# A change to a kernel

A Trainium2 kernel in raw Bass. Each change is traced through the code before it is run; then its result is given, and at the end why.

## The inputs

From the reference program:

~~~python
kernel_name = 'mk_seq_preln_d2_jaxref_r8_4417a1'
~~~

The reference program's inputs, by name, type and shape:

~~~text
L0_attn_x: float32 [2, 1024, 128]
L0_attn_ln1_g: float32 [2, 128]
L0_attn_ln1_b: float32 [2, 128]
L0_attn_ln2_g: float32 [2, 128]
L0_attn_ln2_b: float32 [2, 128]
L0_attn_wq: float32 [2, 128, 128]
L0_attn_bq: float32 [2, 128]
L0_attn_wk: float32 [2, 128, 128]
L0_attn_bk: float32 [2, 128]
L0_attn_wv: float32 [2, 128, 128]
L0_attn_bv: float32 [2, 128]
L0_attn_wo: float32 [2, 128, 128]
L0_attn_w1: float32 [2, 128, 512]
L0_attn_b1: float32 [2, 512]
L0_attn_w2: float32 [2, 512, 128]
L0_ffn_wqkv: float32 [2, 128, 1536]
L0_ffn_q_scale: float32 [2, 64]
L0_ffn_k_scale: float32 [2, 64]
L0_ffn_wo: float32 [2, 512, 128]
L0_ffn_ln_g: float32 [2, 128]
L0_ffn_ln_b: float32 [2, 128]
L0_ffn_w1: float32 [2, 128, 682]
L0_ffn_b1: float32 [2, 682]
L0_ffn_w2: float32 [2, 341, 128]
L0_ffn_b2: float32 [2, 128]
L1_attn_qkv_w: float32 [128, 384]
L1_attn_qkv_b: float32 [384]
L1_attn_rq_w: float32 [128, 32]
L1_attn_rq_b: float32 [32]
L1_attn_rkv_w: float32 [128, 64]
L1_attn_rkv_b: float32 [64]
L1_attn_rout_w: float32 [32, 128]
L1_attn_rout_b: float32 [128]
L1_attn_out_w: float32 [128, 128]
L1_attn_out_b: float32 [128]
L1_attn_gl_w: float32 [8, 1]
L1_attn_gr_w: float32 [8, 1]
L1_ffn_Wr: float32 [128, 64]
L1_ffn_br: float32 [64]
L1_ffn_Wup: float32 [64, 128, 32]
L1_ffn_bup: float32 [64, 32]
L1_ffn_Wgate: float32 [64, 128, 32]
L1_ffn_bgate: float32 [64, 32]
L1_ffn_Wdown: float32 [64, 32, 128]
L1_ffn_bdown: float32 [64, 128]
~~~

## The kernel

This version passes the check below. Parts that the changes do not touch are left out, as marked.

~~~python
from collections import namedtuple
from contextlib import ExitStack
import numpy as np
import concourse.bass as bass
from concourse import mybir
P = 128
T = 2048
SEQ = 1024
NB = T // SEQ
NT = T // P
TPS = SEQ // P
CH = 512
NCH = T // CH
# ... lines 14 to 20 left out
E = 64
EH = 32
# ... lines 23 to 25 left out
EBLK = E * EH // P
# ... lines 27 to 35 left out
ds = bass.ds
def build(nc, a, out):
    ctx = ExitStack()
    with ctx, nc.allow_non_contiguous_dma(reason="biases as columns, one element per partition"):
# ... lines 40 to 44 left out
        def sems(phase, names, stack=ctx):
            if (phase, stack) not in groups:
                groups[phase, stack] = [stack.enter_context(nc.semaphore(f"{phase}_{n}")) for n in names.split()]
            return groups[phase, stack]
        def clear(group):
            nums = sorted(s.num for s in group)
            first = nums[0]
            for n, after in zip(nums, nums[1:] + [None]):
                if after != n + 1:
                    nc.gpsimd.sem_clear(range(first, n + 1))
                    first = after
        def chain(eng, sem, base=0):
# ... lines 57 to 62 left out
        psb = ctx.enter_context(nc.psum_tensor("psb", [P, 8, CH], F32))
        X = sb("X", [P, T])
        H = sb("H", [P, T])
        XL = sb("XL", [P, T])
# ... lines 67 to 73 left out
        bank = [psb[:, i, :] for i in range(8)]
        def cs(c):
            return slice(c * CH, (c + 1) * CH)
# ... lines 77 to 257 left out
        def full_attention(tag, QH, QL, KH, KL, V, scale, result, bias, loads):
            KB = SEQ // P
            units = [(n, h) for n in range(NT) for h in range(2)]
# ... lines 261 to 386 left out
        def window_attention(tag, Q, K, V, VS, masks, prs, pt, scale, weights, dst, first):
# ... lines 388 to 393 left out
            with ExitStack() as st:
# ... lines 395 to 403 left out
                with nc.Block() as block:
# ... lines 405 to 416 left out
                    def _(pe):
# ... lines 418 to 459 left out
                        def project(c):
                            pe.wait_ge(exped, NG - 1 + c // 2)
                            pe.wait_ge(normed, 4 * c + 4)
# ... lines 463 to 479 left out
                    def _(dve):
# ... lines 481 to 487 left out
                        def invert(n):
# ... lines 489 to 491 left out
                            dve.reciprocal(rs[:, n % 2, :], su[:, n % 2, :]).then_inc(inverted, 1)
# ... lines 493 to 497 left out
                        def put(n):
# ... lines 499 to 501 left out
                            dve.tensor_copy(Q[:, j, t:t + CH], bank[6 + n % 2]).then_inc(normed, 1)
# ... lines 503 to 523 left out
                    def _(act):
                        def exp(n):
# ... lines 526 to 528 left out
                            if n >= 2:
                                act.wait_ge(inverted, n - 1)
# ... lines 531 to 534 left out
                        def keep(n):
# ... lines 536 to 538 left out
                            act.activation(pt[:, n % 2, 0:4, :], bank[4].rearrange("p (w n) -> p w n", n=P), ACT.Copy).then_inc(kept_a, 1)
# ... lines 540 to 546 left out
        def local_maxima(tag, Q, KM, masks, ends, first, MT):
            NG = 2 * NT
            g = scored, maxed, split, turned, moved, cleared = sems("maxima", "scored maxed split turned moved cleared")
            with ExitStack() as st:
                mx = sb(f"{tag}_mx", [P, NT, 4, 4], stack=st)
                parts = sb(f"{tag}_parts", [P, 2, 4, 8, 4], BF16, stack=st)
                rest = sb(f"{tag}_rest", [P, 2, 4, 4], stack=st)
# ... lines 554 to 637 left out
        def local_attention(tag, K, QM, VM, MT, masks, minus, ident2, halves, scale, result, bias, acc, ahead):
            NG = 2 * NT
            NP = 2
            g = scored, exped, mixed, cleared, added, parted, joined, swapped, biased, inverted, normed, pooled = sems(
                "local", "scored exped mixed cleared added parted joined swapped biased inverted normed pooled")
            with ExitStack() as st:
# ... lines 644 to 650 left out
                with nc.Block() as block:
                    @block.gpsimd
                    def _(pool):
                        pool.memset(acc, 0.0).then_inc(cleared, 1)
                        for n in range(NT):
# ... lines 656 to 659 left out
                            for i in range(2):
                                if n or i:
                                    pool.wait_ge(joined, 2 * n + i)
                                pool.tensor_tensor(m, x, halves[:, 2 * i:2 * i + 2].unsqueeze(2).broadcast_to([P, 2, P]), ALU.mult).then_inc(parted, 1)
                                pool.wait_ge(parted, 2 * n + i + 1)
                                if n >= 2:
                                    pool.wait_ge(normed, n - 1)
# ... lines 667 to 726 left out
                    def _(dve):
# ... lines 728 to 735 left out
                        def norm(n):
                            own, total = (both[:, n % 2, i, :] for i in range(2))
                            dve.wait_ge(joined, 2 * n + 2)
                            if n:
                                dve.wait_ge(normed, n)
# ... lines 741 to 744 left out
                            dve.reciprocal(sums[:], sums[:]).then_inc(inverted, 1)
                            dve.wait_ge(inverted, n + 1)
                            dve.tensor_tensor(result[:, n * P:(n + 1) * P], own, sums[:], ALU.mult).then_inc(normed, 1)
# ... lines 748 to 772 left out
        def issue(sp, sem, parts):
            for d, s in parts:
                sp.dma_start(d, s).then_inc(sem, 16)
            return 16 * len(parts)
# ... lines 777 to 810 left out
        with ExitStack() as st:
# ... lines 812 to 834 left out
            layer_norm("n0", X, H, loads=lambda sp, sem: issue(sp, sem, attention_weights(0) + [(rot[:], a["c_rot"])]))
            for l in range(LAYERS):
                with ExitStack() as sa:
# ... lines 838 to 844 left out
                    g = loaded, q_rdy, k_rdy, q_out, k_out, q_upper, k_upper, q_rest, k_rest, v_rdy, v_out = sems(
                        "A1", "loaded q_rdy k_rdy q_out k_out q_upper k_upper q_rest k_rest v_rdy v_out", st)
                    with ExitStack() as sc:
                        qf = sb("A_qf", [P, 2, CH], stack=sc)
                        kf = sb("A_kf", [P, 2, CH], stack=sc)
                        def fetch(sp):
                            sp.wait_ge(loaded, issue(sp, loaded, ffn_weights(l)))
                        def multiply(pe, ready, distribute):
                            for c in range(NCH):
                                pe.wait_ge(ready, c + 1)
                                for h in range(HEADS):
# ... lines 856 to 858 left out
                                    pe.matmul(bank[h], wq[:, h, :, :].rearrange("p i d -> p (i d)"), XL[:, cs(c)], start=True, stop=True).then_inc(q_rdy, 1)
                                    if c:
                                        pe.wait_ge(k_out, n - 1)
                                    pe.matmul(bank[2 + h], wk[:, h, :, :].rearrange("p i d -> p (i d)"), XL[:, cs(c)], start=True, stop=True).then_inc(k_rdy, 1)
# ... lines 863 to 868 left out
                        def combine(dve, scale):
                            def rest(n):
# ... lines 871 to 873 left out
                            for c in range(NCH):
                                o = (c * CH) % SEQ
                                for h in range(HEADS):
# ... lines 877 to 881 left out
                                    dve.scalar_tensor_tensor(out=qf[:, h, :], in0=bank[h], scalar=bq[:, h:h + 1],
                                                             in1=rot[:, o:o + CH], op0=ALU.add, op1=ALU.mult).then_inc(q_out, 1)
                                    dve.wait_ge(k_rdy, n + 1)
                                    dve.scalar_tensor_tensor(out=kf[:, h, :], in0=bank[2 + h], scalar=bk[:, h:h + 1],
                                                             in1=rot[:, o:o + CH], op0=ALU.add, op1=ALU.mult).then_inc(k_out, 1)
# ... lines 887 to 896 left out
                        def activate(act, finish):
                            finish(0)
                            finish(1)
                            for c in range(NCH):
                                for h in range(HEADS):
                                    n = 2 * c + h
                                    act.wait_ge(q_out, n + 1)
                                    act.activation(QH[:, h, cs(c)], qf[:, h, :], ACT.Copy).then_inc(q_upper, 1)
                                    act.wait_ge(k_out, n + 1)
                                    act.activation(KH[:, h, cs(c)], kf[:, h, :], ACT.Copy).then_inc(k_upper, 1)
# ... lines 907 to 909 left out
                                act.activation(V3[:, c * 8:(c + 1) * 8, :], bank[4 + c].rearrange("p (g w) -> p g w", w=DH),
                                               ACT.Copy).then_inc(v_out, 1)
                        layer_norm("n1", H, XL, g1[:, 0:1], b1n[:, 0:1],
                                   then=Stage(g, fetch, side, multiply, activate, combine))
                    full_attention("A2", QH, QL, KH, KL, V3, DH ** -0.5, att, bv[:, 0:1],
                                   lambda sp, sem: issue(sp, sem, table_parts(0) + window_weights(0) + [
                                       (mask[:].bitcast(U16), a["c_window"].rearrange("p (v n) -> p v n", v=2))]))
                    project_add("A3", [wo[:]], [att], H)
                g = loaded, hid_rdy, sloped, sig_rdy, hid_out, sum_rdy, added, tabled = sems("A4", "loaded hid_rdy sloped sig_rdy hid_out sum_rdy added tabled", st)
                with ExitStack() as sa:
                    sg = sb("A_sg", [P, 2, CH], stack=sa)
                    hb = sb("A_hb", [P, 2, CH], stack=sa)
                    def fetch(sp):
                        if l + 1 < LAYERS:
                            sp.wait_ge(loaded, issue(sp, loaded, attention_weights(l + 1)))
                    def side(pool):
                        rope_tables(pool, tabled)
                    def multiply(pe, ready, distribute):
                        def down(u):
                            c, j = divmod(u, 4)
                            pe.wait_ge(hid_out, u + 1)
                            last = pe.matmul(bank[4 + c], w2[:, j, :], hb[:, u % 2, :], start=(j == 0), stop=(j == 3))
                            last.then_inc(sum_rdy, 1)
                        for u in range(4 * NCH):
# ... lines 934 to 938 left out
                            pe.matmul(bank[u % 4], w1[:, j * P:(j + 1) * P], XL[:, cs(c)], start=True, stop=True).then_inc(hid_rdy, 1)
# ... lines 940 to 980 left out
        with ExitStack() as st:
            layer_norm("n3", X, H, add=H, shifted=XL)
            for l in range(LAYERS):
                with ExitStack() as sa:
# ... lines 985 to 988 left out
                    g = (loaded, zeroed, staged, made, squared, v_kept, summed, rooted, inv, roped, unit, turned, q_kept, k_kept,
                         dstep, v_moved) = sems("F1", "loaded zeroed staged made squared v_kept summed rooted inv roped unit "
                                                "turned q_kept k_kept dstep v_moved", st)
                    with ExitStack() as sc:
# ... lines 993 to 1009 left out
                        def side(pool):
# ... lines 1011 to 1014 left out
                            def finish(n, o, first):
# ... lines 1016 to 1019 left out
                                pool.tensor_tensor(rs[:, o, :].rearrange("p (h d) -> p h d", d=DH), rs[:, o, :].rearrange("p (h d) -> p h d", d=DH),
                                                   rn[:, o, :].unsqueeze(2).broadcast_to([P, 2 * HEADS, DH]), ALU.mult).then_inc(unit, 1)
# ... lines 1022 to 1063 left out
                        def combine(dve):
                            def rope(n, o, first):
# ... lines 1066 to 1084 left out
                                dve.reciprocal(rn[:, o, :], rn[:, o, :]).then_inc(inv, 1)
# ... lines 1086 to 1090 left out
                        def activate(act, exp):
                            def stage(n, o):
                                act.activation(hst[:, o, :], hs[:, ds(n * P, P)], ACT.Copy).then_inc(staged, 1)
                            def tile(n, o, first, last):
# ... lines 1095 to 1098 left out
                                act.activation(V[:, ds(n, 1), :, :].rearrange("p o h d -> p (o h d)"), bank[4], ACT.Copy).then_inc(v_kept, 1)
# ... lines 1100 to 1103 left out
                            def keep(n):
                                act.wait_ge(turned, n + 1)
                                act.activation(QT[:, :, ds(n * P, P)], bank[5].rearrange("p (j n) -> p j n", n=P), ACT.Copy).then_inc(q_kept, 1)
                                act.activation(KT[:, :, ds(P + n * P, P)], bank[6].rearrange("p (j n) -> p j n", n=P), ACT.Copy).then_inc(k_kept, 1)
# ... lines 1108 to 1129 left out
                g = loaded, drawn, a_rdy, g_rdy, gelu_rdy, hid_out, sum_rdy, added, tabled = sems(
                    "F4", "loaded drawn a_rdy g_rdy gelu_rdy hid_out sum_rdy added tabled", st)
                more = l + 1 < LAYERS
                if not more:
# ... lines 1134 to 1144 left out
                    rows = sb("G_rows", [P, 8], stack=gst)
# ... lines 1146 to 1167 left out
                with ExitStack() as sa:
                    gl = sb("F_gl", [P, 2, CH], stack=sa)
                    hb = sb("F_hb", [P, 2, CH], stack=sa)
                    NJ = len(FFN_BLOCKS)
                    NU = NCH * NJ
                    def fetch(sp):
                        if more:
                            issue(sp, drawn, table_parts(l + 1))
                            sp.wait_ge(loaded, issue(sp, loaded, window_weights(l + 1)))
                        else:
                            sp.wait_ge(loaded, issue(sp, loaded, g_weights()))
# ... lines 1179 to 1193 left out
                    def multiply(pe, ready, distribute):
                        def down(u):
                            c, j = divmod(u, NJ)
                            m = FFN_BLOCKS[j][1]
                            pe.wait_ge(hid_out, u + 1)
                            pe.matmul(bank[4 + c], F_w2[0:m, j, :], hb[0:m, u % 2, :], start=(j == 0), stop=(j == NJ - 1)).then_inc(sum_rdy, 1)
                        for u in range(NU):
# ... lines 1201 to 1206 left out
                            pe.matmul(psb[0:m, 2 * (u % 2), :], F_w1[:, FFN_HID + o:FFN_HID + o + m], XL[:, cs(c)], start=True, stop=True).then_inc(g_rdy, 1)
                            pe.matmul(psb[0:m, 2 * (u % 2) + 1, :], F_w1[:, o:o + m], XL[:, cs(c)], start=True, stop=True).then_inc(a_rdy, 1)
# ... lines 1209 to 1259 left out
        LH = 4
        LD = LH * DH
        LT = H
        with ExitStack() as st:
            with ExitStack() as sa:
# ... lines 1265 to 1270 left out
                g = loaded, qk_rdy, q_out, k_out, v_rdy, v_out, masked = sems("G1", "loaded qk_rdy q_out k_out v_rdy v_out masked", st)
# ... lines 1272 to 1277 left out
                def multiply(pe, ready, distribute):
                    for c in range(NCH):
                        o = 3 * (c % 2)
                        pe.wait_ge(ready, c + 1)
                        for i, out_ in enumerate((q_out, k_out)):
                            if c >= 2:
                                pe.wait_ge(out_, c - 1)
                            pe.matmul(bank[o + i], wqkv[:, i * P:(i + 1) * P], XL[:, cs(c)], start=True, stop=True).then_inc(qk_rdy, 1)
# ... lines 1286 to 1307 left out
                def activate(act, finish):
                    for c in range(NCH):
# ... lines 1310 to 1315 left out
                        for j in range(4):
                            own = VM[:, 4 * c + j, :].rearrange("p (h n) -> p h n", h=4)[:, :, 0:P].rearrange("p h (q n) -> p h q n", q=4)[:, :, :, 0:DH]
                            act.activation(own, psb[:, o + 2, j * P:(j + 1) * P].rearrange("p (q h d) -> p h q d", q=4, h=4), ACT.Copy).then_inc(v_out, 1)
# ... lines 1319 to 1337 left out
            g = (rq_rdy, proj, rq_out, keyed, valued, scored, maxed, split, turned, moved, rescored, exped, mixed,
                 inverted, normed, emptied) = sems(
                "G3", "rq_rdy proj rq_out keyed valued scored maxed split turned moved rescored exped mixed "
                "inverted normed emptied", st)
            with ExitStack() as sa, nc.Block() as block:
# ... lines 1343 to 1348 left out
                rest = sb("G_lrest", [P, 2, NT, LH], stack=sa)
# ... lines 1350 to 1359 left out
                def _(dve):
# ... lines 1361 to 1363 left out
                    dve.tensor_tensor(rkz[:, :, :, :], rk[:, :].rearrange("p (b l) -> p b l", b=NB).unsqueeze(2).broadcast_to([P, NB, LH, LAT]),
                                      rows[:, 0:LH].unsqueeze(1).unsqueeze(3).broadcast_to([P, NB, LH, LAT]), ALU.mult).then_inc(keyed, 1)
                    dve.wait_ge(proj, 2)
                    dve.tensor_tensor(rvz[:, :, :, :], psb[:, 6, 0:NB * LD].rearrange("p (b n) -> p b n", b=NB).unsqueeze(2).broadcast_to([P, NB, 2, LD]),
                                      own[:, :, :].unsqueeze(1).broadcast_to([P, NB, 2, LD]), ALU.mult).then_inc(valued, 1)
# ... lines 1369 to 1379 left out
                    dve.tensor_copy(parts[:, :, 2, :], rest[:, 1, :, :]).then_inc(split, 1)
# ... lines 1381 to 1385 left out
                    dve.reciprocal(inv[:], bank[1]).then_inc(inverted, 1)
                    dve.wait_ge(inverted, 1)
                    dve.tensor_tensor(LO[:], bank[0], inv[:], ALU.mult).then_inc(normed, 1)
                    dve.wait_ge(normed, 1)
                    dve.tensor_scalar(LO[:], LO[:], brkv[:, 1:2], None, ALU.add).then_inc(normed, 1)
                    dve.wait_ge(normed, 2)
# ... lines 1392 to 1460 left out
            g = rem_rdy, rem, gate_rdy, gate, diff, prod, mixd, out_rdy, added = sems("G4", "rem_rdy rem gate_rdy gate diff prod mixd out_rdy added", st)
# ... lines 1462 to 1515 left out
        PAIRS = EBLK // 2
        with ExitStack() as st:
            wr = sb("M_wr", [P, E], stack=st)
            br = sb("M_br", [P, E], stack=st)
# ... lines 1520 to 1525 left out
            rden = sb("M_rden", [P, 2 * NT], stack=st)
            wd = sb("M_wd", [P, 2, P], stack=st)
            sel = sb("M_sel", [P, 2, P], stack=st)
            def up_weights(b, o):
                return [(wu[:, o, :].rearrange("p (e h) -> p e h", h=EH), a["L1_ffn_Wup"][ds(4 * b, 4)].rearrange("e d h -> d e h")),
                        (wg[:, o, :].rearrange("p (e h) -> p e h", h=EH), a["L1_ffn_Wgate"][ds(4 * b, 4)].rearrange("e d h -> d e h")),
                        (bu[:, o:o + 1], a["L1_ffn_bup"].rearrange("e (h o) -> (e h) o", o=1)[ds(b * P, P), :]),
                        (bg[:, o:o + 1], a["L1_ffn_bgate"].rearrange("e (h o) -> (e h) o", o=1)[ds(b * P, P), :])]
            def down_weights(b, o):
                return [(wd[:, o, :], a["L1_ffn_Wdown"][ds(4 * b, 4)].rearrange("e h d -> (e h) d")),
                        (sel[:, o, :], a["c_select"][:, ds(b * P, P)])]
            def issue(sp, sem, parts):
                for d, s in parts:
                    sp.dma_start(d, s).then_inc(sem, 16)
                return 16 * len(parts)
            layer_norm("n6", X, XL, loads=lambda sp, sem: issue(
                sp, sem, [(wr[:], a["L1_ffn_Wr"]), (br[:], a["L1_ffn_br"].rearrange("(o e) -> o e", o=1).broadcast_to([P, E])),
                          (qi[:], a["c_ranks"].rearrange("p (o n) -> p o n", o=2)), (tri[:], a["c_before"])] + up_weights(0, 0) + up_weights(1, 1)))
            hall = sb("M_hall", [P, EBLK * T], stack=st)
            SAB = sb("M_SAB", [P, 2, SEQ], stack=st)
            FSF = SAB[0:E, :, :].rearrange("p a n -> p (a n)")
# ... lines 1547 to 1558 stand in the diff
                while k:
                    half_steps.append((p, k))
                    k //= 2
                p *= 2
            NHS = len(half_steps)
            ends_to = np.cumsum([0] + [int(k != p) for p, k in half_steps]).tolist()
            full_steps, k = [], SEQ // 2
            while k >= GROUP:
# ... lines 1567 to 1578 left out
            NU = EBLK * NCH
            TAIL = 5
            SLOTS = 12
# ... lines 1582 to 1585 left out
            with ExitStack() as sa, nc.Block() as block:
                ST = sb("M_ST", [P, SEQ], stack=sa)
                FAB = sb("M_FAB", [P, 3, SEQ], stack=sa)
                raw_gates = sb("M_gates", [P, SLOTS - 6, CH], stack=sa)
                lg = FAB[:, 2, :].rearrange("p (t e) -> p t e", e=E)
                Gb = psb[:, 4:8, :].rearrange("p a n -> p (a n)")
                less_b = SAB[:, :, :].rearrange("p a n -> p (a n)").bitcast(BF16).rearrange("p (a n) -> p a n", a=2)
                tied_b = sb("M_tied", [P, 2, P], BF16, stack=sa)
                onesb = sb("M_onesb", [P, 1], BF16, stack=sa)
                onesf = sb("M_onesf", [P, 1], stack=sa)
# ... lines 1596 to 1601 stand in the diff
                Gc = sb("M_Gc", [P, NT], stack=sa)
                fewer = sb("M_fewer", [P, NT], stack=sa)
                picks = sb("M_picks", [P, NT], stack=sa)
                need = sb("M_need", [P, 8], stack=sa)
                def hall_of(u):
                    b, c = divmod(u, NCH)
                    return hall[:, b * T + c * CH:b * T + (c + 1) * CH]
                def late_gate(u):
# ... lines 1610 to 1613 left out
                    return FAB[:, 2, cs(k - 4)] if k < 6 else raw_gates[:, k - 6, :]
                def wait_read(engine, n):
                    engine.wait_ge(gated, min(n, FIRST))
                    if n > FIRST:
                        engine.wait_ge(copied, n - FIRST)
                @block.sync
                def _(sp):
                    issue(sp, load[2], up_weights(2, 2))
                    issue(sp, loaded, [(bd[0:E, :], a["L1_ffn_bdown"]), (bd[E:P, :], a["L1_ffn_bdown"])] + down_weights(0, 0) + down_weights(1, 1))
                    for b in range(3, EBLK):
# ... lines 1624 to 1633 stand in the diff
                            sp.wait_ge(closed, 1)
                        else:
                            sp.wait_ge(normed, 4 * c)
                        sp.dma_start(o[:, 4 * c:4 * c + 4, :], H[:, cs(c)].rearrange("p (j n) -> p j n", n=P)).then_inc(stored, 16)
                    sp.wait_ge(stored, 16 * NCH)
                @block.tensor
                def _(pe):
                    def unit(u):
# ... lines 1642 to 1647 left out
                        elif u == 1:
                            pe.wait_ge(soft, 3)
                        elif u:
                            pe.wait_ge(kept, u - 1)
                        pe.matmul(bank[k], wu[:, b % 3, :], XL[:, cs(c)], start=True, stop=True).then_inc(up_rdy, 1)
                        if ahead[u] is not None:
                            wait_read(pe, ahead[u] + 1)
                        pe.matmul(bank[k + 1], wg[:, b % 3, :], XL[:, cs(c)], start=True, stop=True).then_inc(gate_rdy, 1)
                    for h in range(2):
                        for t in range(TPS):
                            last = pe.matmul(psb[:, h, t * E:(t + 1) * E], XL[:, (h * TPS + t) * P:(h * TPS + t + 1) * P], wr[:], start=True, stop=True)
# ... lines 1659 to 1661 left out
                    for h in range(2):
                        pe.wait_ge(scored, h + 1)
                        for t in range(TPS):
                            last = pe.transpose(psb[0:E, 2 + 2 * h + t // 4, (t % 4) * P:(t % 4 + 1) * P], lg[:, h * TPS + t, :], ident[:])
# ... lines 1666 to 1670 left out
                    for k in reversed(range(NCH)):
                        for n in range(4 * k, 4 * k + 4):
                            last = pe.transpose(Gb[:, n * P:(n + 1) * P], Gc[:, n:n + 1].broadcast_to([P, P]), ident[:])
                        last.then_inc(spread, 1)
                    for i, m in enumerate(reversed(range(NT))):
# ... lines 1676 to 1696 left out
                    def idle_products(n):
                        for _ in range(n):
                            pe.matmul(bank[1], fold[:], XL[:, 0:CH], start=True, stop=True)
                    pe.wait_ge(rstep, 7)
                    pe.matmul(psb[:, 0, 2:3], fold[:], need[:, 3:4], start=True, stop=True).then_inc(folded, 1)
                    idle_products(2)
                    pe.wait_ge(rstep, 10)
# ... lines 1704 to 1736 stand in the diff
                        for t in range(NT):
                            if t % 4 == 0:
                                pe.wait_ge(rest, t // 4 + 1)
                            fs = FS2[:, t * P:(t + 1) * P]
                            pe.matmul(psb[:, 4 + t // 4, t % 4 * P:(t % 4 + 1) * P], fs.bitcast(F32), bd[:],
                                      start=(t % 4 == 0), stop=False, skip_group_check=True)
# ... lines 1743 to 1752 stand in the diff
                        b, c = divmod(u, NCH)
                        act.wait_ge(up_rdy, u + 1)
                        act.activation(hall[:, b * T + c * CH:b * T + (c + 1) * CH], bank[pair_bank[u]], ACT.Silu, bias=bu[:, b % 3:b % 3 + 1]).then_inc(silu, 1)
                        if u >= FIRST:
                            act.wait_ge(gate_rdy, u + 1)
                            if u - FIRST >= SLOTS:
                                act.wait_ge(joined, u - FIRST - SLOTS + 1)
# ... lines 1760 to 1763 left out
                    halves = [psb[0:E, 2 + 2 * h:4 + 2 * h, :].rearrange("p a n -> p (a n)") for h in range(2)]
                    unit(0)
                    act.wait_ge(turned, 1)
                    act.activation(SAB[0:E, 0, :], halves[0], ACT.Copy).then_inc(lower, 1)
                    act.activation(ST[0:E, :], halves[0], ACT.Copy).then_inc(kept, 1)
                    unit(1)
                    act.wait_ge(upper, 1)
                    act.activation(ST[E:P, :], halves[1], ACT.Copy).then_inc(kept, 1)
                    unit(2)
                    for i, (p, k) in enumerate(half_steps):
                        _, _, e = views(SAB[:, i % 2, :], p, k)
                        _, _, d = views(SAB[:, 1 - i % 2, :], p, k)
                        if e is not None:
# ... lines 1777 to 1779 left out
                            act.activation(d, e, ACT.Copy).then_inc(ended, 1)
# ... lines 1781 to 1783 left out
                    for c in range(NCH):
                        act.wait_ge(xturned, c + 1)
                        act.activation(X[:, cs(c)], bank[2], ACT.Copy).then_inc(xkept, 1)
                    for u in range(NU - TAIL, NU):
                        unit(u)
                    act.wait_ge(built, 6)
                    act.activation(ones2[:], onesf[:, 0:1].broadcast_to([P, 2]), ACT.Copy)
                    act.wait_ge(loaded, 16 * 6)
                    for o in range(2):
                        act.activation(selr[:, o, :], sel[:, o, :], ACT.Copy).then_inc(picked, 1)
# ... lines 1794 to 1804 stand in the diff
                    for t in range(4):
                        act.activation(H[:, t * P:(t + 1) * P], psb[:, 4, t * P:(t + 1) * P], ACT.Identity,
                                       scale=rden[:, 2 * t:2 * t + 1]).then_inc(inverted, 1)
                @block.gpsimd
                def _(pool):
                    pool.memset(onesf[:], 1.0)
                    pool.memset(onesb[:], 1.0)
                    step = chain(pool, built)
                    step(pool.memset(carry[:], 0.0))
                    for r in range(2):
                        rows = slice(r * E, (r + 1) * E)
                        for h in range(2):
                            step(pool.tensor_copy(fold[rows, h * E:(h + 1) * E], ident[rows, rows]))
                    pool.tensor_copy(carry[0:E, E:P], ident[0:E, 0:E]).then_inc(built, 1)
                    pool.wait_ge(spread, 1)
                    for u in range(FIRST, NU):
                        pool.wait_ge(copied, u - FIRST + 1)
                        pool.tensor_tensor(hall_of(u), hall_of(u), late_gate(u), ALU.mult).then_inc(joined, 1)
                    pool.wait_ge(joined, NU - FIRST)
                    pool.wait_ge(xkept, 1)
                    pool.wait_ge(inverted, 6)
                    pool.tensor_tensor(H[:, cs(0)], H[:, cs(0)], X[:, cs(0)], ALU.add).then_inc(closed, 1)
                @block.vector
                def _(dve):
                    def unit(u):
# ... lines 1830 to 1832 left out
                        h = hall_of(u)
# ... lines 1834 to 1839 left out
                    spreads = [t.unsqueeze(2).broadcast_to([P, TPS, E]) for t in tops]
                    step = chain(dve, soft)
                    for h in range(2):
                        dve.wait_ge(logit, h + 1)
                        step(dve.tensor_tensor(halves[h], psb[:, h, :].rearrange("p (t e) -> p t e", e=E),
                                               br[:, :].unsqueeze(1).broadcast_to([P, TPS, E]), ALU.add))
# ... lines 1846 to 1853 left out
                    dve.tensor_scalar(SAB[E:P, 0, :], psb[0:E, 4:6, :].rearrange("p a n -> p (a n)"), -1.0, None, ALU.mult).then_inc(upper, 1)
# ... lines 1855 to 1882 left out
                    for h in range(2):
                        for o in range(2):
                            last = dve.tensor_copy(Gc[o * E:(o + 1) * E, h * TPS:(h + 1) * TPS],
                                                   G[h * E:(h + 1) * E, :].rearrange("p (m o) -> p m o", o=2)[:, :, o])
# ... lines 1887 to 1891 left out
                    for i, m in enumerate(reversed(range(NT))):
# ... lines 1893 to 1897 left out
                        dve.tensor_scalar(less_b[:, m % 2, m * P:T], Gb[:, m * P:T], s, None, ALU.is_le, ALU.add, accum_out=fewer[:, m:m + 1]).then_inc(less, 1)
# ... lines 1899 to 1903 left out
                    w1, w2, w3 = (FAB[:, i, :] for i in range(3))
# ... lines 1905 to 1918 left out
                    step(dve.tensor_tensor_scan(w3, onesf[:, 0:1].broadcast_to([P, SEQ]), w2, 0.0, ALU.mult, ALU.add))
                    dve.wait_ge(folded, 3)
                    step(dve.scalar_tensor_tensor(out=need[:, 0:1], in0=need[:, 1:2], scalar=float(GROUP), in1=psb[:, 0, 4:5],
                                                  op0=ALU.mult, op1=ALU.subtract))
                    step(dve.scalar_tensor_tensor(out=w3, in0=w3, scalar=need[:, 0:1], in1=w2, op0=ALU.is_le, op1=ALU.mult))
                    step(dve.tensor_tensor(w1, w1, w3, ALU.add))
                    for h in range(2):
                        r = slice(h * E, (h + 1) * E)
                        dve.tensor_tensor(FSF[:, h * SEQ:(h + 1) * SEQ], w1[r, :], ST[r, :], ALU.mult).then_inc(chosen, 1)
                    for c in range(NCH):
                        dve.wait_ge(split, c + 1)
# ... lines 1930 to 1952 stand in the diff
                        if t % 4 == 0:
                            dve.wait_ge(down_n, EBLK * NCH - NCH + t // 4 + 1)
                        dve.scalar_tensor_tensor(out=H[:, t * P:(t + 1) * P], in0=psb[:, 4 + t // 4, t % 4 * P:(t % 4 + 1) * P],
                                                 scalar=rden[:, 2 * t:2 * t + 1], in1=X[:, t * P:(t + 1) * P],
                                                 op0=ALU.mult, op1=ALU.add).then_inc(normed, 1)
def constants():
    f = np.float32
# ... lines 1960 to 1963 left out
    first, second = np.tile(np.cos(rad), (1, 2)), np.tile(np.sin(rad), (1, 2))
    rot = np.ones((SEQ, 64), f)
    rot[:, :32] = second + first * np.where(np.arange(32) % 2 == 0, f(-1), f(1))
    c["c_rot"] = np.ascontiguousarray(np.tile(rot, (1, 2)).T)
# ... lines 1968 to 1972 left out
    base = ((half + f(0.4 * 64)) / f(1.4 * 64)).astype(f)
    sc = (base[None, :] ** ((t - SEQ // 2) / f(32))[:, None]).astype(f)
# ... lines 1975 to 2034 left out
~~~

## The check

Each version is built for the chip and then run in the instruction-level simulator with its race detector on. The run must end, and the outputs must be finite and agree with the reference within bounds. A version can fail by a data race, a semaphore race, a deadlock, NaN or inf, wrong values, a read of memory that it has not written, or a refusal by the build. The simulator fills memory that was never written with NaN and refuses most reads of bytes that still belong to an earlier tile. The race detector takes semaphore waits and drains, with what follows from them, as order. Queue order serves between TensorE's matmuls and transposes, except in the row-tile case below; on another engine it does not order a compute instruction's write after an earlier compute instruction's read, whatever the distance. It also counts as data races, when nothing orders them, two engines on one PSUM bank and 32-partition quadrant, reads included; two matmuls from different row tiles of one tiling mode into one bank and quadrant; and two Pool instructions in which different Q7 cores both read or both write the same 16 partitions, the cores being counted from each operand's start partition. A wait on an engine's compute instruction covers its earlier compute instructions. Most reads of SBUF or PSUM bytes last written under another tensor's name are refused, padding included.

## Change 1, to the kernel above

~~~diff
--- before.py
+++ after.py
@@ -1547,12 +1547,15 @@
             FS2 = sb("M_FS2", [P, T], F32R, stack=st)
             g = (loaded, load0, load1, load2, up_rdy, gate_rdy, silu, gated, built, logit, soft, shifted, exped, scored, turned, lower, upper, kept,
                  compared, ended, summed, spread, less, tied, counted, rstep, folded, chosen, split, rest, copied, joined, xturned, xkept,
-                 down0, down1, picked, fs_rdy, hid, down_n, totalled, inverted, normed, closed, stored) = sems(
+                 down0, down1, written, rows0, rows1, rows2, rows3, picked, fs_rdy, hid, down_n, totalled, inverted, normed, closed, stored) = sems(
                 "M0", "loaded load0 load1 load2 up_rdy gate_rdy silu gated built logit soft shifted exped scored turned lower upper kept "
                 "compared ended summed spread less tied counted rstep folded chosen split rest copied joined xturned xkept "
-                "down0 down1 picked fs_rdy hid down_n totalled inverted normed closed stored", st)
+                "down0 down1 written rows0 rows1 rows2 rows3 picked fs_rdy hid down_n totalled inverted normed closed stored", st)
             load = (load0, load1, load2)
             down_load = (down0, down1)
+            rows_load = (rows0, rows1, rows2, rows3)
+            fs_rows = nc.dram_tensor("m_fs_rows", [E, T], F32, kind="Internal").ap()
+            SPREAD = 2
             half_steps, p = [], 1
             while p < SEQ:
                 k = p
@@ -1596,6 +1599,14 @@
                 fold, carry = centres
                 selr = sb("M_selr", [P, 2, P], F32R, stack=sa)
                 hb = raw_gates[:, 0:2, :]
+                row_slots = [raw_gates[:, 2:5, :].rearrange("p a n -> p (a n)"), XL[:, CH:T],
+                             FAB[:, :, :].rearrange("p a n -> p (a n)")[:, 0:3 * CH], FAB[:, :, :].rearrange("p a n -> p (a n)")[:, 3 * CH:6 * CH]]
+                def rows_landed(b):
+                    return 64 * len([v for v in range(SPREAD, b + 1) if v % 4 == b % 4])
+                def selects_to(b):
+                    return NCH * min(b, SPREAD) + max(b - SPREAD, 0)
+                def select_bank(b, c):
+                    return b % 2 if b >= SPREAD else c % 2
                 m1 = sb("M_m1", [P, NT], stack=sa)
                 G = sb("M_G", [P, NT], stack=sa)
                 Gm = sb("M_Gm", [P, NT], stack=sa)
@@ -1624,10 +1635,21 @@
                         wait_read(sp, (b - 2) * NCH)
                         issue(sp, load[b % 3], up_weights(b, b % 3))
                     sp.wait_ge(loaded, 16 * 6)
-                    with sp.Fori(1, PAIRS) as i:
-                        for o in range(2):
-                            sp.wait_ge(down_n, (2 * i + o - 1) * NCH)
-                            issue(sp, down_load[o], down_weights(2 * i + o, o))
+                    sp.wait_ge(chosen, 2)
+                    sp.dma_start(fs_rows, FSF).then_inc(written, 16)
+                    sp.wait_ge(written, 16)
+                    def rows(b):
+                        for e in range(4):
+                            sp.dma_start(row_slots[b % 4][32 * e:32 * e + 32, :], fs_rows[4 * b + e:4 * b + e + 1, CH:T].broadcast_to([EH, T - CH])).then_inc(rows_load[b % 4], 16)
+                    sp.wait_ge(fs_rdy, 1)
+                    for b in range(SPREAD, EBLK):
+                        if b == SPREAD:
+                            rows(b)
+                            rows(b + 1)
+                        sp.wait_ge(down_n, (b - 1) * NCH)
+                        issue(sp, down_load[b % 2], down_weights(b, b % 2))
+                        if b + 2 < EBLK:
+                            rows(b + 2)
                     o = out.rearrange("b (n p) d -> p (b n) d", p=P)
                     for c in range(NCH):
                         if c == 0:
@@ -1704,33 +1726,24 @@
                     pe.matmul(psb[:, 0, 4:5], fold[:], need[:, 5:6], start=True, stop=False)
                     pe.matmul(psb[:, 0, 4:5], carry[:], need[:, 6:7], start=False, stop=True).then_inc(folded, 1)
                     idle_products(6)
-                    def select(u, c, o):
-                        pe.matmul(bank[c % 2], selr[:, o, :], FS2[:, cs(c)], start=True, stop=True).then_inc(fs_rdy, 1)
-                    def down(u, c, o):
-                        pe.wait_ge(hid, u + 1)
+                    def select(b, c):
+                        if c == 0:
+                            pe.wait_ge(picked, b + 1)
+                        if b == 0:
+                            pe.wait_ge(rest, c + 1)
+                        if b >= SPREAD:
+                            pe.wait_ge(hid, NCH * (b - 2) + (1 if b - 2 >= SPREAD else NCH - 1 + b % 2))
+                        elif b or c >= 2:
+                            pe.wait_ge(hid, NCH * b + c - 1)
+                        pe.matmul(bank[select_bank(b, c)], selr[:, b % 2, :], FS2[:, cs(c)], start=True, stop=True).then_inc(fs_rdy, 1)
+                    def down(b, c):
+                        if c == 0 and b >= 2:
+                            pe.wait_ge(down_load[b % 2], (b // 2) * 2 * 16)
+                        pe.wait_ge(hid, NCH * b + c + 1)
                         for j in range(4):
-                            last = pe.matmul(psb[:, 4 + c, j * P:(j + 1) * P], hb[:, c % 2, j * P:(j + 1) * P], wd[:, o, :],
+                            last = pe.matmul(psb[:, 4 + c, j * P:(j + 1) * P], hb[:, c % 2, j * P:(j + 1) * P], wd[:, b % 2, :],
                                              start=False, stop=True, skip_group_check=True)
                         last.then_inc(down_n, 1)
-                    def pair(i, first):
-                        for o in range(2):
-                            for c in range(NCH):
-                                u = (2 * i + o) * NCH + c
-                                if c == 0:
-                                    pe.wait_ge(picked, 2 * i + o + 1)
-                                if first and o == 0:
-                                    pe.wait_ge(rest, c + 1)
-                                if not (first and o == 0 and c < 2):
-                                    pe.wait_ge(hid, u - 1)
-                                select(u, c, o)
-                                if first and u == 1:
-                                    base()
-                                if c:
-                                    down(u - 1, c - 1, o)
-                                elif not (first and o == 0):
-                                    down(u - 1, NCH - 1, 1 - o)
-                                if c == 0 and not first:
-                                    pe.wait_ge(down_load[o], i * 2 * 16)
                     def base():
                         pe.wait_ge(loaded, 16 * 6)
                         pe.wait_ge(xkept, NCH)
@@ -1743,10 +1756,19 @@
                         for t in range(NT):
                             last = pe.matmul(psb[:, 2, 2 * t:2 * t + 2], FS2[:, t * P:(t + 1) * P], ones2[:], start=True, stop=True)
                         last.then_inc(totalled, 1)
-                    pair(0, True)
-                    with pe.Fori(1, PAIRS) as i:
-                        pair(i, False)
-                    down(EBLK * NCH - 1, NCH - 1, 1)
+                    units = [(b, c) for b in range(EBLK) for c in range(NCH)]
+                    select(0, 0)
+                    select(0, 1)
+                    base()
+                    for u, (b, c) in enumerate(units):
+                        if b < SPREAD:
+                            if u + 2 < NCH * SPREAD:
+                                down(b, c)
+                                select(*units[u + 2])
+                                continue
+                        if c == 2 and b + 1 >= SPREAD and b + 1 < EBLK:
+                            select(b + 1, 0)
+                        down(b, c)
                 @block.scalar
                 def _(act):
                     def unit(u):
@@ -1794,11 +1816,10 @@
                     for c in range(NCH):
                         act.wait_ge(chosen, c // 2 + 1)
                         act.activation(FS2[0:E, cs(c)], FSF[:, cs(c)], ACT.Copy).then_inc(split, 1)
-                    with act.Fori(1, PAIRS) as i:
-                        for o in range(2):
-                            act.wait_ge(down_load[o], i * 2 * 16)
-                            act.wait_ge(fs_rdy, (2 * i + o - 1) * NCH)
-                            act.activation(selr[:, o, :], sel[:, o, :], ACT.Copy).then_inc(picked, 1)
+                    for b in range(2, EBLK):
+                        act.wait_ge(down_load[b % 2], (b // 2) * 2 * 16)
+                        act.wait_ge(fs_rdy, selects_to(b - 1))
+                        act.activation(selr[:, b % 2, :], sel[:, b % 2, :], ACT.Copy).then_inc(picked, 1)
                     act.wait_ge(joined, NU - FIRST)
                     act.wait_ge(inverted, 2)
                     act.wait_ge(down_n, EBLK * NCH - NCH + 1)
@@ -1930,23 +1951,23 @@
                         if c % 2 == 0:
                             dve.wait_ge(chosen, c // 2 + 1)
                         dve.tensor_tensor(FS2[E:P, cs(c)], FSF[:, cs(c)], FS2[0:E, cs(c)], ALU.subtract).then_inc(rest, 1)
-                    def pair(i, first):
-                        for o in range(2):
-                            for c in range(NCH):
-                                u = (2 * i + o) * NCH + c
-                                dve.wait_ge(fs_rdy, u + 1)
-                                if not (first and o == 0 and c < 2):
-                                    dve.wait_ge(down_n, u - 1)
-                                dve.tensor_tensor(hb[:, c % 2, :], hall[:, ds((2 * i + o) * T + c * CH, CH)], bank[c % 2],
-                                                  ALU.mult).then_inc(hid, 1)
-                                if first and u == 3:
-                                    dve.wait_ge(totalled, 1)
-                                    dve.tensor_scalar(rden[:], psb[:, 2, 0:2 * NT], 1e-6, None, ALU.add).then_inc(inverted, 1)
-                                    dve.wait_ge(inverted, 1)
-                                    dve.reciprocal(rden[:], rden[:]).then_inc(inverted, 1)
-                    pair(0, True)
-                    with dve.Fori(1, PAIRS) as i:
-                        pair(i, False)
+                    for b in range(EBLK):
+                        for c in range(NCH):
+                            u = NCH * b + c
+                            if u >= 2:
+                                dve.wait_ge(down_n, u - 1)
+                            if b < SPREAD or c == 0:
+                                dve.wait_ge(fs_rdy, selects_to(b) + c + 1)
+                                fs = bank[select_bank(b, c)]
+                            else:
+                                dve.wait_ge(rows_load[b % 4], rows_landed(b))
+                                fs = row_slots[b % 4][:, (c - 1) * CH:c * CH]
+                            dve.tensor_tensor(hb[:, c % 2, :], hall_of(u), fs, ALU.mult).then_inc(hid, 1)
+                            if u == 3:
+                                dve.wait_ge(totalled, 1)
+                                dve.tensor_scalar(rden[:], psb[:, 2, 0:2 * NT], 1e-6, None, ALU.add).then_inc(inverted, 1)
+                                dve.wait_ge(inverted, 1)
+                                dve.reciprocal(rden[:], rden[:]).then_inc(inverted, 1)
                     dve.wait_ge(inverted, 2)
                     dve.wait_ge(xkept, NCH)
                     for t in range(4, NT):
~~~

### Trace

Step 1. Hunks in order.
- Names: five new semaphores (written, rows0 to rows3), a DRAM tensor `m_fs_rows` [64, 2048] F32, `SPREAD = 2`.
- `row_slots`: views [128, 1536] of raw_gates slots 2 to 4, of XL columns 512 to 2047, and the two halves of FAB (3072 columns); also `rows_landed`, `selects_to`, `select_bank`.
- Sync queue: the Fori is unrolled. FSF goes to DRAM, and `rows(b)` broadcasts four expert rows to 32 partitions each. Semaphores: chosen, written, fs_rdy, down_n, down_load, rows_load.
- TensorE: `select(b, c)` and `down(b, c)`, banks 0/1 and 4 to 7; a new issue order replaces `pair`.
- ScalarE: the picked loop is unrolled, waiting on `selects_to(b - 1)`.
- VectorE: the hid loop is unrolled. From block 2 on, chunk 0 comes from PSUM and chunks 1 to 3 from row slots.

Step 2. Is the FSF bounce legal and ordered? VectorE makes FSF with `then_inc(chosen, 1)` twice. Sync waits `chosen, 2`, stores, and waits `written, 16` before any broadcast read. That is the full DMA count, which the Trainium skill requires before a dependent DMA. Both sides of the store are F32 [64, 2048]. The broadcast copies `fs_rows[4b+e, CH:T]` to partitions 32e to 32e+31, the expert layout that `wd` uses ("e h d -> (e h) d", h = 32). Values are exact FSF where the old path summed upper and rest parts, so the values agree.

Step 3. Are the row slots free? Blocks 2 and 3 use FAB, which held w1 to w3 and two late gates; block 4 uses raw_gates slots 2 to 4; block 5 uses XL. The last visible reads of w1 precede `chosen` 2, which Sync awaits. The gates are read by Pool with `joined`. VectorE reads every `hall_of(u)` in a loop that shows no joined wait, before or after the change, so the covering wait stands in omitted lines and cannot be quoted. The XL products of TensorE are issued before the downs, and `rows(5)` waits for down_n 8 on that engine. raw_gates 2:5 does not touch hb in 0:2. Nothing here shows a fault, with the joined point resting on unseen lines.

Step 4. Row reuse and counts. `rows(b + 2)` follows `down_n >= 4(b-1)`. For b = 4, rows(6) rewrites the slot of block 2 after down_n 12, which needed hid 12, hence all reads of block 2. Waits: rows_landed(2) = 64, rows_landed(6) = 128, each four DMAs of 16. rows(6) cannot raise the count early, since the VectorE wait at 64 precedes hid 12. The last trip, b = 15, issues no rows; rows(15) was issued at b = 13. Clean.

Step 5. Weights. `down_weights(b, b%2)` gives 32 per block; the waits are 32·(b//2): 32 for b = 2 and 3, 224 for b = 15. The overwrite follows down_n 4(b-1), meaning block b-2 has ended. ScalarE overwrites `selr[:, b%2]` after `selects_to(b-1)`: b = 2 gives 4, b = 3 gives 8, b = 4 gives 9, exactly the selects through block b-2. These agree with the issue order.

Step 6. Could the new order deadlock? At (b, 2) TensorE issues `select(b + 1, 0)`, needing picked b+2, which needs the load that Sync issues after down_n 4b. By then downs through (b, 1) are issued, giving 4b+2. VectorE at (1, 2), u = 6, needs down_n 5 and fs_rdy 7; both are earlier on TensorE. Later, `down(b, 2)` needs hid 4b+3, fed by rows already requested. No cycle appears.

Step 7. PSUM banks 0 and 1, select by select. For b < 2, `select_bank` is c % 2, so bank 0 serves u = 0, 2, 4, 6 and bank 1 serves u = 1, 3, 5, 7. For b >= 2 it is b % 2. Waits of the first trips: select(0,2) awaits hid 1, select(0,3) hid 2, select(1,0) hid 3, select(1,1) hid 4, select(1,2) hid 5, select(1,3) hid 6. Each covers the read of the previous user of its bank.

Now the first spread block. select(2, 0) goes to bank 0, whose previous user is select(1, 2), read by VectorE at u = 6 with hid becoming 7. Its wait is `NCH * (b - 2) + (1 if b - 2 >= SPREAD else NCH - 1 + b % 2)`, which is 0 + 3 + 0 = 3. Seven is needed.

Step 8. Does something else order that write? TensorE at u = 4 runs down(1,0) (hid 5) and select(1,2); at u = 5, down(1,1) (hid 6) and select(1,3) (hid 6). At u = 6, `u + 2 < NCH * SPREAD` is 8 < 8, false, so control falls to `if c == 2 and b + 1 >= SPREAD`, and select(2, 0) is issued before `down(1, 2)`, which alone awaits hid 7. The other wait is picked 3: ScalarE needs down_load[0] 32 and fs_rdy 4, and Sync needs down_n 4. None reaches hid 7. The strongest knowledge is hid 6, u = 5.

On the other side, VectorE's u = 6 read of bank 0 waits for fs_rdy 7 and down_n 5, neither later than select(2, 0). So a TensorE write of bank 0 over all quadrants and a VectorE read of the same bank have no order between them. The Trainium skill's PSUM page names TensorE write against VectorE read on one bank and quadrant as a collision. If the write wins, u = 6 also multiplies by block 2's selection.

Step 9. Neighbours of that formula. select(3, 0), bank 1: 4 + 4 = 8, covering u = 7. select(4, 0), bank 0: 8 + 1 = 9, covering u = 8. select(15, 0): 52 + 1 = 53, covering u = 52, the chunk 0 of block 13. Only block 2 is short.

Step 10. VectorE counts: fs_rdy for b = 2 is 8 + 1, for b = 3 is 9 + 1, matching the issue order. hb is rewritten after down_n u-1. In the spread product both inputs are SBUF tensors starting at partition 0. base() still follows select(0, 1), and rden still awaits totalled.

Step 11. Weighing. The certain fault is the unordered write of bank 0 by select(2, 0) against VectorE's read at u = 6. It holds on every schedule for a detector built on semaphore order, and no hang or refusal was found ahead of it. Wrong values would be a later consequence. The forecast is a data race on PSUM bank 0.

Verdict before the run: it fails with a data race (chance of passing: 4 in 100).

### Result

The version failed with a data race.

~~~text
PsumBankConflict: PSUM bank conflict (core 0): PE WRITE(psb) and the earlier DVE READ(psb) both use PSUM bank 0, partitions 0-31, and nothing orders them: the earlier instruction is DVE instruction #1360 and engine PE is only synchronized with DVE instructions through #1359.
Prior Instruction I-16062 : DVE TensorTensor wait:S[M0_fs_rdy]>=7 out=[dt.float32@M_gates_set:[[3072, 128], [1, 512]]] in=[dt.float32@M_hall_set+3072:[[32768, 128], [1, 512]], dt.float32@psb_set:[[4096, 128], [1, 512]]] op=AluOpType.mult  update:S[M0_hid]++1
Current Instruction I-14749 :  PE Matmult wait:S[M0_hid]>=3 out=[dt.float32@psb_set:[[4096, 128], [1, 512]]] in=[dt.float32r@M_FS2_set:[[2048, 128], [1, 512]], dt.float32r@M_selr_set:[[256, 128], [1, 128]]] start_tensor_calc=True stop_tensor_calc=True tile_size=(128, 128) tile_position=(0, 0)  update:S[M0_fs_rdy]++1
~~~

## Trying a fix

Steps 7 and 8 found it: DVE #1360, waiting M0_fs_rdy>=7, is the u = 6 read of bank 0; the PE Matmult waiting M0_hid>=3 is select(2, 0), synchronized only through #1359. The repair must require hid 7, keeping 8 for select(3, 0).

~~~diff
--- before.py
+++ after.py
@@ -1733,5 +1733,5 @@
                             pe.wait_ge(rest, c + 1)
                         if b >= SPREAD:
-                            pe.wait_ge(hid, NCH * (b - 2) + (1 if b - 2 >= SPREAD else NCH - 1 + b % 2))
+                            pe.wait_ge(hid, NCH * (b - 2) + 1 if b - 2 >= SPREAD else NCH * SPREAD - 1 + b % 2)
                         elif b or c >= 2:
                             pe.wait_ge(hid, NCH * b + c - 1)
~~~

The waits become 7 for b = 2 and 8 for b = 3; later blocks keep 4(b - 2) + 1. Hid 7 needs fs_rdy 7 and down_n 5, both from TensorE instructions issued before select(2, 0), so no deadlock follows. The remaining risk is a race hidden behind this one, chiefly a row slot still read by Pool: the covering joined wait likely stands in left-out VectorE lines before chosen. Counts and row reuse otherwise recount cleanly. Chance of passing: 85 in 100.

The patched version passed the check.

The run confirms the guard: no race is left on bank 0, and the new wait closed no cycle (not run on a chip). The patch cures the fault. It gives up only the overlap of `select(2, 0)` with the VectorE read of u = 6 in the bank it writes; the row slots and the new issue order stay. The forecast's joined wait remains a guess at left-out lines. The code shows no second place to mend.

## Why change 1 failed

The rule is from the message and the Trainium skill's PSUM page: a TensorE write and a VectorE read of one bank and quadrant need order. Before the change `pe.wait_ge(hid, u - 1)` gave 7 at u = 8. The page reports PSUM_COLLISION and mostly wrong reads when the two overlap, and no other wait orders this pair, so a chip is exposed too (not run).

The trace in hindsight. Steps 7 and 8 decided it, and they hold. Step 9 holds on recount: 8 for b = 3, 9 for b = 4, 53 for b = 15, so block 2 alone was short. Step 3 left open the Pool reads of late gates in FAB and raw_gates, because the covering `joined` wait is in lines left out; the patched version keeps those row slots and differs from the failing one only in this guard, which settles that doubt for the check, not for a chip.

To carry over. When a software-pipelined schedule changes a PSUM bank's rotation, compute the reuse wait for the first write of each bank after the switch from that bank's actual previous reader, and evaluate the expression for each of those writes.
